# A change to a kernel

A Trainium2 kernel in raw Bass. Each change is traced through the code before it is run; then its result is given, and at the end why.

## The inputs

From the reference program:

~~~python
kernel_name = 'mk_prb_d1_jaxref_r8_855086'
_drawn_inputs = setup_inputs
def setup_inputs(seed: int=0):
    np.random.seed(seed)
    _w = jnp.asarray
    def _L0_attn_setup():
        import jax, jax.numpy as jnp
        import numpy as np
        DIM = 128
        NUM_HEADS = 16
        key = jax.random.key(seed)
        k_x, k_qw, k_qb, k_pw, k_pb = jax.random.split(key, 5)
        x = jax.random.normal(k_x, (2, 256, DIM), dtype=jnp.float32)
        s = 1.0 / np.sqrt(DIM)
        qkv_w = jax.random.uniform(k_qw, (3 * DIM, DIM), minval=-s, maxval=s, dtype=jnp.float32)
        qkv_b = jax.random.uniform(k_qb, (3 * DIM,), minval=-s, maxval=s, dtype=jnp.float32)
        proj_w = jax.random.uniform(k_pw, (DIM, DIM), minval=-s, maxval=s, dtype=jnp.float32)
        proj_b = jax.random.uniform(k_pb, (DIM,), minval=-s, maxval=s, dtype=jnp.float32)
        return {'x': x, 'qkv_w': qkv_w, 'qkv_b': qkv_b, 'proj_w': proj_w, 'proj_b': proj_b}
    _L0_attn_in = _L0_attn_setup()
    def _L0_ffn_setup():
        import jax, jax.numpy as jnp
        import numpy as np
        B, T, D, H, E, TOPK = (2, 256, 128, 512, 8, 2)
        def sq_relu(x):
            return jnp.square(jax.nn.relu(x))
        key = jax.random.key(seed)
        ks = jax.random.split(key, 6)
        s = 0.02
        return {'x': jax.random.normal(ks[0], (B, T, D), dtype=jnp.float32), 'W_router': jax.random.normal(ks[1], (D, E), dtype=jnp.float32) * s, 'W_up': jax.random.normal(ks[2], (E, D, H), dtype=jnp.float32) * s, 'W_down': jax.random.normal(ks[3], (E, H, D), dtype=jnp.float32) * s, 'W_sh_up': jax.random.normal(ks[4], (D, H), dtype=jnp.float32) * s, 'W_sh_down': jax.random.normal(ks[5], (H, D), dtype=jnp.float32) * s}
    _L0_ffn_in = _L0_ffn_setup()
    _d = {'L0_attn_x': _L0_attn_in['x'], 'L0_attn_qkv_w': _L0_attn_in['qkv_w'], 'L0_attn_qkv_b': _L0_attn_in['qkv_b'], 'L0_attn_proj_w': _L0_attn_in['proj_w'], 'L0_attn_proj_b': _L0_attn_in['proj_b'], 'L0_ffn_W_router': _L0_ffn_in['W_router'], 'L0_ffn_W_up': _L0_ffn_in['W_up'], 'L0_ffn_W_down': _L0_ffn_in['W_down'], 'L0_ffn_W_sh_up': _L0_ffn_in['W_sh_up'], 'L0_ffn_W_sh_down': _L0_ffn_in['W_sh_down']}
    _x0 = _d['L0_attn_x']
    _d['L0_attn_x'] = jax.random.normal(jax.random.fold_in(jax.random.key(seed), 1), (16, 256, 128), dtype=_x0.dtype)
    del _x0
    return _d
def setup_inputs(seed=0):
    import zlib
    import numpy as np
    out = dict(_drawn_inputs(seed))
    spreads = {}
    factors = {'L0_ffn_W_router': 3.229, 'L0_ffn_W_up': 3.105, 'L0_ffn_W_down': 2.84}
    for name, (base, spread) in spreads.items():
        noise = np.random.default_rng([zlib.crc32(name.encode()), seed]).standard_normal(out[name].shape)
        drawn = base * np.exp(spread * noise) if base else spread * noise
        out[name] = jnp.asarray(drawn.astype(out[name].dtype))
    for name, factor in factors.items():
        out[name] = (out[name] * factor).astype(out[name].dtype)
    return out
~~~

## The kernel

This version passes the check below. Parts that the changes do not touch are left out, as marked.

~~~python
from contextlib import ExitStack
import concourse.bass as bass
from concourse import mybir
F32 = mybir.dt.float32
F32R = mybir.dt.float32r
I32 = mybir.dt.int32
ALU = mybir.AluOpType
ACT = mybir.ActivationFunctionType
AX_X = mybir.AxisListType.X
P = 128
B, T, D = 16, 256, 128
NH, HD = 16, 8
QUADS, LANES = 4, 4
TT = T // P
TILES = B * TT
E, H = 8, 512
# ... lines 17 to 21 left out
VW = 32
ONE = 2 * HD
CHUNK = 4
CHUNKS = TILES // CHUNK
# ... lines 26 to 29 left out
PAIRS = TILES + E - 1
NT = 2 * PAIRS
LATE = FFNS - 4
ROUTED_AT = 9
TURN = {(-2, 3): 1, (-2, 5): 2, (-1, 0): 3, (-1, 2): 4, (-1, 4): 5, (-1, 6): 6, (-1, 7): 7}
# ... lines 35 to 40 stand in the diff
EARLY = 1
ADDED = [(b, j) for b in range(ROUTED_AT + 1, ROUTED_AT + 5) for j in (1, 4, 7)] + [(B - 2, 2), (B - 1, 1)]
ADD = {s: c for c, s in enumerate(ADDED)}
# ... lines 44 to 46 left out
WIDE = 256
FILL = {(-2, 3): 22, (-1, 0): 16}
def build(nc, x, wqkvT, bqkv, wprojT, bproj, w_router, w_up, w_down, w_sup, w_sdown, slots, results, out):
    with ExitStack() as ctx:
        tagged = nc.dram_tensor("tagged", (NT * P, ROW), F32, kind="Internal").ap()
        answers = nc.dram_tensor("answers", (W * P + NT * P, D), F32, kind="Internal").ap()
        def sb(name, shape, dt=F32):
            return ctx.enter_context(nc.sbuf_tensor(name, shape, dt))
        def bank(name, n=1):
            return ctx.enter_context(nc.psum_tensor(name, [P, 512 * n], F32))
        def sem(name):
            return ctx.enter_context(nc.semaphore(name))
        X = sb("X", [P, TILES, ROW])
        xT_hi = sb("xT_hi", [P, B * T], F32R)
        xT_lo = sb("xT_lo", [P, B * T], F32R)
        up_hi = sb("up_hi", [P, H], F32R)
        up_lo = sb("up_lo", [P, H], F32R)
        block_w = sb("block_w", [P, 4, H])
        block_hi = sb("block_hi", [P, 2, H], F32R)
        block_lo = sb("block_lo", [P, 2, H], F32R)
        block_relu = sb("block_relu", [P, 2, 2 * T])
        down_w = sb("down_w", [P, FFNS, HC, D])
        w_hi = sb("w_hi", [P, E + 3 * D], F32R)
        w_lo = sb("w_lo", [P, E + 3 * D], F32R)
        wv_hi, wv_lo = (w[:, E:E + D] for w in (w_hi, w_lo))
        wqk_hi, wqk_lo = (w[:, E + D:].rearrange("p (n d) -> p n d", n=2) for w in (w_hi, w_lo))
        wproj = sb("wproj", [P, D])
        wrouter = sb("wrouter", [P, E])
        ident = sb("ident", [P, P])
        bias = sb("bias", [P, 2])
        bias_rows = sb("bias_rows", [P, 2 * D])
# ... lines 78 to 92 left out
        pair_hi = sb("pair_hi", [P, 2, P], F32R)
        pair_lo = sb("pair_lo", [P, 2, P], F32R)
# ... lines 95 to 102 stand in the diff
        k_bands = sb("k_bands", [P, BANDS, QUADS, T], F32R)
        v_ones = sb("v_ones", [P, 2, TT, NH * VW])
        probs = sb("probs", [P, 4, 1024])
        maxes = sb("maxes", [P, 2, TT, LANES, 2])
        max_rows = sb("max_rows", [8, 2, T], F32R)
        out_raw = sb("out_raw", [P, 2, T])
        recips = sb("recips", [P, 2, 2 * TT * LANES])
# ... lines 110 to 118 stand in the diff
        xs = [a.rearrange("p (k d) -> p k d", d=ROW) for a in
# ... lines 120 to 127 stand in the diff
            return down_w[:, LATE:].rearrange("p e c d -> p (e c d)")[:, k * w:k * w + w].rearrange("p (t e) -> p t e", e=E)
        sbank = bank("sbank", 2)
        tbank = bank("tbank", 2)
        obank = bank("obank")
        pbank = bank("pbank")
        wbank = bank("wbank")
        fbank = bank("fbank")
# ... lines 135 to 147 left out
        v_ones_set = sem("v_ones_set")
# ... lines 149 to 153 left out
        bias_ready = sem("bias_ready")
# ... lines 155 to 160 left out
        pooled_ready = sem("pooled_ready")
        chunk_turned = sem("chunk_turned")
# ... lines 163 to 168 stand in the diff
        expert_starts_ready = sem("expert_starts_ready")
        selectors_ready = sem("selectors_ready")
        same_ready = sem("same_ready")
        later_ready = sem("later_ready")
        tile_sums_done = sem("tile_sums_done")
        tile_sums_kept = sem("tile_sums_kept")
        counts_kept = sem("counts_kept")
        chosen_ready = sem("chosen_ready")
# ... lines 177 to 191 left out
        result_ready = sem("result_ready")
# ... lines 193 to 198 left out
        resid_biased = sem("resid_biased")
        qk_projected = sem("qk_projected")
# ... lines 201 to 207 stand in the diff
        relu_ready = sem("relu_ready")
        hidden0_ready = sem("hidden0_ready")
        hidden1_ready = sem("hidden1_ready")
        batch_projected = sem("batch_projected")
# ... lines 212 to 219 left out
        values_done = sem("values_done")
# ... lines 221 to 229 left out
        def wait(eng, s, n):
            if n > 0:
                eng.wait_ge(s, n)
# ... lines 233 to 254 left out
        def _(sp):
# ... lines 256 to 265 left out
            sp.dma_start(rawsh, w_sup).then_inc(shared_up_loaded, 16)
            tokens(3, 20, 26)
            tokens(4, 26, 32)
            sp.dma_start(down_w[:, 0], w_sdown.rearrange("(c p) d -> p c d", p=P)).then_inc(shared_down_loaded, 16)
            rows_of = wprojT.rearrange("(n g q d) c -> n q g d c", n=2, g=2, q=LANES)
            for n in range(2):
                for q in range(LANES):
                    for g in range(2):
                        to = 64 * n + 16 * q + HD * g
                        sp.dma_start(wproj[to:to + HD], rows_of[n, q, g]).then_inc(weights_loaded[4], 16)
            sp.wait_ge(bands_set, 2)
            def residual(b):
                sp.dma_start(resid[:, b % 2, :].rearrange("p (t d) -> p t d", t=TT),
                             xv[:, b * TT:b * TT + TT, :]).then_inc(resid_loaded[b % 2], 16)
            def place(c, dst, src, part):
# ... lines 281 to 287 stand in the diff
                place(c, q_bands, part_hi[:, r, 0, :], 0)
# ... lines 289 to 295 stand in the diff
                sp.wait_ge(max_rows_ready, 2 * c + n + 1)
                sp.dma_start(q_bands[TOP::32, c % BANDS, 2 * n:2 * n + 2, :].bitcast(F32),
                             max_rows[:, n, :].bitcast(F32)).then_inc(maxes_placed[n], 16)
            def store(c):
                if c < LAST:
                    sp.wait_ge(batch_final, c + 1)
                else:
                    sp.wait_ge(late_final, c - LAST + 1)
                sp.dma_start(ov[:, c * TT:c * TT + TT, :], X[:, c * TT:c * TT + TT, 0:D]).then_inc(stored, 16)
            def gather(c):
                wait(sp, batch_final, c - RING + 1)
                rows_ = answers[0:W * P, :].rearrange("(p w) d -> p w d", w=W)
                sp.dma_start(gathered[:, c % RING], rows_[:, c * 2 * TT:(c + 1) * 2 * TT, :]).then_inc(rows_gathered[c % RING], 16)
# ... lines 309 to 336 left out
            def routed():
# ... lines 338 to 353 left out
                sp.wait_ge(batch_added, ROUTED_AT)
# ... lines 355 to 363 left out
            for b in ITERATIONS:
                body(b)
                if b in (1, 2, 4, 5):
                    if b == 4:
                        sp.wait_ge(places_ready, 2)
# ... lines 369 to 374 stand in the diff
                    routed()
            for c in range(LAST + 1, B):
                store(c)
            sp.wait_ge(stored, 16 * B)
        @block.gpsimd
        def _(pool):
            nc.gpsimd.memset(ident[:], 0.0).then_inc(ident_ready, 1)
# ... lines 382 to 385 left out
            nc.gpsimd.memset(v_ones[:], 0.0).then_inc(v_ones_set, 1)
# ... lines 387 to 395 stand in the diff
                nc.gpsimd.iota(tags[:], pattern=[[1, 2], [2, TILES]], base=-W * P, channel_multiplier=W,
# ... lines 397 to 399 left out
                nc.gpsimd.iota(block_index[:], pattern=[[1, PAIRS]], base=0, channel_multiplier=0,
                               allow_small_or_imprecise_dtypes=True).then_inc(selectors_ready, 1)
            def add_bias(b):
                pool.wait_ge(resid_loaded[b % 2], 16 * (b // 2 + 1))
                x2 = resid[:, b % 2, :].rearrange("p (t d) -> p t d", t=TT)
                nc.gpsimd.tensor_tensor(x2, x2, bias_rows[:, D:].unsqueeze(1).to_broadcast([P, TT, D]),
                                        ALU.add).then_inc(resid_biased, 1)
# ... lines 407 to 446 left out
            def split(src):
                nc.gpsimd.tensor_copy(up_hi[:], src).then_inc(up_hi_ready, 1)
                pool.wait_ge(up_hi_ready, 1)
                nc.gpsimd.tensor_tensor(up_lo[:], src, up_hi[:].bitcast(F32), ALU.subtract).then_inc(up_lo_ready, 1)
# ... lines 451 to 460 left out
            for h in range(2):
# ... lines 462 to 469 stand in the diff
                ins.then_inc(pool_link, 1)
                pool.wait_ge(pool_link, links[0])
            def place():
# ... lines 473 to 476 left out
                for k in range(2):
# ... lines 478 to 482 left out
                    nc.gpsimd.tensor_tensor(tags[:, k, :], tags[:, k, :], chosen_rows[:, 2, :], ALU.subtract).then_inc(tags_set, 1)
                    pool.wait_ge(places_ready, k + 1)
# ... lines 485 to 491 stand in the diff
                    add_bias(b)
                if b == FIRST[0]:
                    place()
                    pool.wait_ge(slots_zeroed, 32)
                for j in range(SLOTS):
                    if b > 1 and j == 3:
                        add_bias(b)
                    if (b, j) >= FIRST and sent < 2 * TILES:
                        after_scores(b, j)
                        dispatch(sent)
                        sent += 1
                    if (b, j) in ADD:
                        add_rows(ADD[b, j])
                if b == ROUTED_AT:
                    for p in range(-1, PAIRS + 1):
                        routed_step(p)
        @block.scalar
        def _(act):
            def high_part(c):
                act.wait_ge(chunk_turned, c + 1)
                nc.scalar.activation(xT_hi[:, 512 * c:512 * c + 512], t_half[c % 2], ACT.Copy).then_inc(xT_hi_ready, 1)
# ... lines 513 to 515 left out
            def standardise(c):
                for t in range(CHUNK * c, CHUNK * c + CHUNK):
                    ins = nc.scalar.activation(X[:, t, 0:D], X[:, t, 0:D], ACT.Identity, bias=norms[:, 2, t:t + 1],
                                               scale=norms[:, 1, t:t + 1])
# ... lines 520 to 536 left out
            nc.scalar.activation(bias_rows[:], wbank[:, 128:384], ACT.Copy).then_inc(bias_ready, 1)
            act.wait_ge(bias_ready, 1)
            def after(b):
                if b == -2:
# ... lines 541 to 544 left out
                    act.dma_start(dst[:, 0:4 * some].rearrange("p (n w) -> p n w", w=some),
                                  src.unsqueeze(1).to_broadcast([P, 4, some])).then_inc(slots_zeroed, 16)
# ... lines 547 to 570 stand in the diff
                nc.scalar.activation(out_raw[:, n], obank[:, n * T:n * T + T], ACT.Copy).then_inc(out_kept, 1)
            def keep_maxima(c, n):
                act.wait_ge(maxes_turned, 2 * c + n + 1)
                wait(act, maxes_placed[n], 16 * c)
                a = T * (1 - n)
                nc.scalar.activation(max_rows[:, n, :], wbank[0:8, a:a + T], ACT.Copy).then_inc(max_rows_ready, 1)
            def keep_attn_T(c, with_maxima):
# ... lines 578 to 580 left out
                wait(act, batch_projected, c)
# ... lines 582 to 600 stand in the diff
                    if A:
                        act.wait_ge(scores_T_done, b * SLOTS + j + 1)
                        wait(act, values_done, b * QUADS + j // 2 - 1)
                        nc.scalar.activation(probs[:, j % 4, :], tbank[:], ACT.Exp, scale=SCALE).then_inc(exps_ready, 1)
                    if j == 0 and A:
# ... lines 606 to 618 stand in the diff
                        keep_output(b, 0)
                    if j == 4 and F:
                        keep_attn_T(b - 1, N)
                    if j == 4 and N:
# ... lines 623 to 628 stand in the diff
                    act.wait_ge(s, n)
            def step(p, i, c):
                if has(p + 1):
                    act.wait_ge(block_w_loaded[(c + 1) % 4], i * 16 + ((c + 1) // 4 + 1) * 16)
                    wait_any(block_up_done, p * 2)
                    nc.scalar.activation(block_hi[:, (c + 1) % 2, :], block_w[:, (c + 1) % 4, :], ACT.Copy).then_inc(block_hi_ready, 1)
                if has(p):
                    for k in range(2):
                        act.wait_ge(block_up_done, p * 2 + (k + 1))
                        wait_any(block_squared, p * 2 + (k - 1))
                        nc.scalar.activation(block_relu[:, k, :], (t_half, (wbank[:], fbank[:]))[c % 2][k], ACT.Relu).then_inc(block_relu_ready, 1)
                if has(p + 1):
                    act.wait_ge(pair_turned, p + 2)
                    nc.scalar.activation(pair_hi[:].rearrange("p k d -> p (k d)"), s_half[0][:, 0:2 * P],
                                         ACT.Copy).then_inc(pair_hi_ready, 1)
                if has(p - 1):
# ... lines 645 to 647 left out
                    nc.scalar.activation(ys[:, 2 * r:2 * r + 2, :].rearrange("p k d -> p (k d)"), pbank[:, 0:2 * D],
                                         ACT.Copy).then_inc(result_ready, 1)
            for b in ITERATIONS:
# ... lines 651 to 656 stand in the diff
            chain = [0]
# ... lines 658 to 661 left out
            def statistics(t0, t1):
# ... lines 663 to 670 left out
                nc.vector.tensor_scalar(norms[:, 0, t0:t1], mean_var[:, t0:t1, 1], EPS, None, ALU.add).then_inc(variances_ready, 1)
# ... lines 672 to 687 left out
            def low_part(c):
                dve.wait_ge(xT_hi_ready, c + 1)
                cols = slice(512 * c, 512 * c + 512)
# ... lines 691 to 736 left out
            def choose(j):
# ... lines 738 to 743 left out
                def first(k):
                    link(nc.vector.tensor_reduce(chosen_rows[:, 2, :], work, AX_X, ALU.max))
                    link(nc.vector.tensor_tensor(table(1 + k), work, bc(chosen_rows[:, 2, :]), ALU.is_equal))
# ... lines 747 to 753 stand in the diff
                    best(0, p)
                if j == 3:
                    first(0)
                if j == 4:
                    link(nc.vector.scalar_tensor_tensor(out=rest, in0=table(1), scalar=-2.0, in1=p, op0=ALU.mult, op1=ALU.add))
                if j == 5:
# ... lines 760 to 766 stand in the diff
                if j == 8:
                    link(nc.vector.tensor_scalar(chosen_rows[:, 2, :], chosen_rows[:, 2, :], 1e-6, None, ALU.add))
# ... lines 769 to 773 left out
            def place(j):
# ... lines 775 to 782 left out
                if j == 1:
# ... lines 784 to 787 left out
                    nc.vector.tensor_scalar(tile_counts[:, 4, 1:E], ends[:, 0:E - 1], float(2 * P), None, ALU.mult).then_inc(expert_starts_ready, 1)
# ... lines 789 to 791 left out
                if j >= 2:
                    for e in ((0, 1, 2), (3, 4), (5, 6))[j - 2]:
                        link(nc.vector.scalar_tensor_tensor(out=block_expert[:], in0=block_index[:], scalar=ends[0:1, e:e + 1],
                                                            in1=block_expert[:], op0=ALU.is_ge, op1=ALU.add))
# ... lines 796 to 809 stand in the diff
                wait(dve, maxes_turned, 2 * (c - 1) + g // 2 + 1)
                nc.vector.tensor_reduce(maxes[:, g // 2, :, 2 * pair:2 * pair + 2, g % 2].rearrange("p t q -> p q t"),
                                        sbank[:].rearrange("p (q t k) -> p q t k", q=2, t=TT), AX_X, ALU.max,
                                        negate=True).then_inc(maxes_ready, 1)
# ... lines 814 to 832 stand in the diff
                m = wbank[:, 0:TT * P].rearrange("p (t q c) -> p t q c", t=TT, q=LANES)
                nc.vector.reciprocal(recips[:, n, :].rearrange("p (t q g) -> p t q g", t=TT, q=LANES), m[:, :, :, ONE::HD]).then_inc(recips_ready, 1)
# ... lines 835 to 842 left out
            def add_batch(c):
                dve.wait_ge(batch_projected, c + 1)
# ... lines 845 to 869 left out
            def body(b):
                F, A, N, Q = has_end(b), has_values(b), has_maxima(b), has_projections(b)
                for j in range(SLOTS):
# ... lines 873 to 882 left out
                    if (b, j) in FINAL:
# ... lines 884 to 899 stand in the diff
                        add_batch(b - 1)
# ... lines 901 to 903 left out
            def step(p, i, c):
                if has(p + 1):
                    dve.wait_ge(block_hi_ready, p + 2)
                    nc.vector.tensor_tensor(block_lo[:, (c + 1) % 2, :], block_w[:, (c + 1) % 4, :],
                                            block_hi[:, (c + 1) % 2, :].bitcast(F32), ALU.subtract).then_inc(block_lo_ready, 1)
# ... lines 909 to 930 left out
        def _(pe):
            def three(o, lh, ll, rh, rl):
                nc.tensor.matmul(o, lh, rl, start=True, stop=False)
                nc.tensor.matmul(o, ll, rh, start=False, stop=False)
                return nc.tensor.matmul(o, lh, rh, start=False, stop=True)
            def transposed(c):
# ... lines 937 to 940 left out
                else:
                    pe.wait_ge(pooled_ready, c + 1 - (CHUNKS - POOLED))
                wait(pe, xT_lo_ready, c - 1)
                for t in range(CHUNK):
                    ins = nc.tensor.transpose(t_half[c % 2][:, t * P:t * P + P], X[:, CHUNK * c + t, 0:D], ident[:])
                ins.then_inc(chunk_turned, 1)
# ... lines 947 to 959 stand in the diff
            for qk in range(2):
                a = 1024 + D * qk
# ... lines 962 to 964 left out
            fill(6)
# ... lines 966 to 1009 stand in the diff
                    if c == 0:
                        pe.wait_ge(counts_kept, 1)
                else:
                    pe.wait_ge(relu_ready, 2 * c + 1)
# ... lines 1014 to 1017 left out
            def down_and_project(c, t):
                pe.wait_ge(hidden0_ready, c + 1)
                pe.wait_ge(hidden1_ready, c + 1)
# ... lines 1021 to 1058 left out
                ins.then_inc(attn_turned, 1)
            def values(c, g):
# ... lines 1061 to 1066 stand in the diff
                for kt in range(TT):
                    for q in range(LANES):
# ... lines 1069 to 1072 left out
                ins.then_inc(values_done, 1)
            def scores(b, j):
                N, A = has_maxima(b), has_values(b)
# ... lines 1076 to 1103 left out
            def body(b):
                F, A, N, Q = has_end(b), has_values(b), has_maxima(b), has_projections(b)
                for j in range(SLOTS):
                    if b == -1 and j == 0:
                        pe.wait_ge(v_ones_set, 2)
                        pe.wait_ge(weights_loaded[4], 16 * NH)
# ... lines 1110 to 1113 left out
                    if j == 0:
                        if A:
                            wait(pe, attn_ready, 2 * b - 1)
# ... lines 1117 to 1119 left out
                        if F:
                            values(b - 1, 3)
# ... lines 1122 to 1129 stand in the diff
                            up(b - 1, 0)
                        if b == B - 1:
# ... lines 1132 to 1143 left out
                    if j == 3:
                        if F and A:
# ... lines 1146 to 1153 stand in the diff
                        if N:
                            if b == 0:
# ... lines 1156 to 1163 left out
                    if j == 6 and A:
# ... lines 1165 to 1167 left out
                            pe.wait_ge(max_rows_ready, 2 * b + 3)
                        turn(b, 0)
# ... lines 1170 to 1176 stand in the diff
                        route(ROUTE[b, j])
            def wait_any(s, n):
# ... lines 1179 to 1182 left out
            def step(p, i, c):
# ... lines 1184 to 1199 left out
                if has(p - 1):
                    wait_any(result_ready, p - 1)
# ... lines 1202 to 1208 left out
                if has(p + 1):
                    pe.reg_load(experts[(c - 1) % 2], block_down[0:1, bass.ds(p + 1, 1)])
# ... lines 1211 to 1218 stand in the diff
                pe.wait_ge(block_expert_ready, 2)
                pe.wait_ge(down_loaded, 16 * E)
                steps(step, pe)
            for b in ITERATIONS:
                body(b)
                if b == -1:
                    pe.wait_ge(xT_lo_ready, CHUNKS)
# ... lines 1226 to 1246 left out
~~~

## The check

Each version is built for the chip and then run in the instruction-level simulator with its race detector on. The run must end, and the outputs must be finite and agree with the reference within bounds. A version can fail by a data race, a semaphore race, a deadlock, NaN or inf, wrong values, a read of memory that it has not written, or a refusal by the build. The simulator fills memory that was never written with NaN and refuses most reads of bytes that still belong to an earlier tile.

## Change 1, to the kernel above

~~~diff
--- before.py
+++ after.py
@@ -35,6 +35,8 @@
 ROUTE = {(-2, 2): 0, (-1, 1): 1, (-1, 3): 2, (-1, 4): 3, (-1, 5): 4, (-1, 7): 5, (0, 0): 6, (0, 1): 7}
 CHOOSE = {(0, 3): (0, 1), (0, 4): (2,), (0, 5): (3,), (0, 6): (4,), (0, 7): (5,), (1, 0): (6,), (3, 0): (7,), (3, 3): (8,), (3, 5): (9,), (3, 6): (10,)}
 PLACE = {(1, 2): 0, (1, 3): 1, (2, 2): 2, (3, 2): 3, (4, 2): 4}
+PROJECT = {(c - 2, 1) if c < 3 else (0, 3): (c, (0, 1)) for c in range(4)}
+PROJECT.update({(c - 3, 1 + 2 * qk): (c, (qk,)) for c in range(4, B) for qk in range(2)})
 FIRST = (1, 6)
 W = 2 * TILES
 ROW = D + 1
@@ -95,8 +97,12 @@
         gathered = sb("gathered", [P, RING, 2 * TT, D])
         resid = sb("resid", [P, 2, TT * D])
         early = sb("early", [P, EARLY, TT * D])
-        later = sb("later", [P, 2, TILES * E])
+        later = sb("later", [P, 2, TILES * E], F32R)
         same = sb("same", [P, E])
+        same_once = sb("same_once", [P, E], F32R)
+        sel = sb("sel", [P, 2, P], F32R)
+        chosen = sb("chosen", [P, TILES, E], F32R)
+        tile_sums = sb("tile_sums", [P, 2, P], F32R)
         part_hi = sb("part_hi", [P, 2, 2, T], F32R)
         part_lo = sb("part_lo", [P, 2, 2, T], F32R)
         q_bands = sb("q_bands", [P, BANDS, QUADS, T], F32R)
@@ -110,9 +116,10 @@
         attn = sb("attn", [P, TT, D])
         attn_T = sb("attn_T", [P, T])
         relu_T = sb("relu_T", [P, 2 * T])
+        relu_T1 = sb("relu_T1", [P, 2 * T])
         hidden_T = sb("hidden_T", [P, HC, T])
+        v_late = sb("v_late", [P, B - 10, TT * (E + D)])
         rows = probs[0:1].rearrange("p a b -> p (a b)")
-        sel = gathered[:, 0, 0:2, :]
         rawsh = out_raw[:].rearrange("p n t -> p (n t)")
         wst = gathered[:, 1].rearrange("p a d -> p (a d)")[:, 0:3 * D]
         homes = gathered[:, 1:3].rearrange("p r a d -> p (r a d)")
@@ -120,8 +127,16 @@
               (homes[:, 0:2 * ROW], homes[:, 2 * ROW:4 * ROW], homes[:, 4 * ROW:6 * ROW], relu_T[:, 0:2 * ROW])]
         hr = probs[:, 0:2].rearrange("p r (c m) -> p r c m", c=HC)
         ys = gathered[:, 0]
+        def v_home(c):
+            w = TT * (E + D)
+            if c < 7:
+                a = block_w[:].rearrange("p r h -> p (r h)")[:, c * w:c * w + w]
+            elif c < 10:
+                a = block_relu[:].rearrange("p r h -> p (r h)")[:, (c - 7) * w:(c - 6) * w]
+            else:
+                a = v_late[:, c - 10, :]
+            return a.rearrange("p (t w) -> p t w", t=TT)
         last_hidden = block_w[:].rearrange("p r (c m) -> p (r c) m", m=T)[:, 0:HC]
-        tile_sums = gathered[:, 0, 2:4, :]
         counts = down_w[:, LATE:].rearrange("p e c d -> p (e c d)")[:, 6 * TILES * E:7 * TILES * E + E]
         def table(k):
             w = TILES * E
@@ -163,6 +178,7 @@
         xT_hi_ready = sem("xT_hi_ready")
         xT_lo_ready = sem("xT_lo_ready")
         logits_ready = sem("logits_ready")
+        v_kept = sem("v_kept")
         exp_logits_ready = sem("exp_logits_ready")
         dve_link = sem("dve_link")
         pool_link = sem("pool_link")
@@ -201,7 +217,6 @@
         qk_hi_ready = sem("qk_hi_ready")
         qk_lo_ready = sem("qk_lo_ready")
         bands_placed = [sem("bands_placed0"), sem("bands_placed1")]
-        v_projected = sem("v_projected")
         v_ready = sem("v_ready")
         attn_turned = sem("attn_turned")
         attn_T_ready = sem("attn_T_ready")
@@ -281,7 +296,7 @@
                 sp.dma_start(dst[part::4, c % BANDS, :, :].bitcast(F32), src.bitcast(F32)).then_inc(bands_placed[c % 2], 16)
             def bands(c):
                 r = c % 2
-                sp.wait_ge(qk_hi_ready, c + 1)
+                sp.wait_ge(qk_hi_ready, 2 * c + 2)
                 if c == 1:
                     sp.wait_ge(slots_zeroed, 32)
                 wait(sp, scores_T_done, (c - BANDS + 1) * SLOTS)
@@ -289,7 +304,7 @@
                 place(c, q_bands, part_hi[:, r, 0, :], 2)
                 place(c, k_bands, part_hi[:, r, 1, :], 0)
                 place(c, k_bands, part_hi[:, r, 1, :], 1)
-                sp.wait_ge(qk_lo_ready, c + 1)
+                sp.wait_ge(qk_lo_ready, 2 * c + 2)
                 place(c, q_bands, part_lo[:, r, 0, :], 1)
                 place(c, k_bands, part_lo[:, r, 1, :], 2)
             def maxima(c, n):
@@ -369,6 +384,7 @@
                     for e in {1: range(2), 2: range(2, 4), 4: range(4, 6), 5: range(6, 8)}[b]:
                         sp.dma_start(down_w[:, e + 1], w_down[e].rearrange("(c p) d -> p c d", p=P)).then_inc(down_loaded, 16)
                 if b == 6:
+                    sp.wait_ge(v_ready, 7)
                     for q in range(4):
                         load_w(q, q)
                 if b == ROUTED_AT:
@@ -387,9 +403,9 @@
             pool.wait_ge(v_ones_set, 1)
             nc.gpsimd.memset(v_ones[:].rearrange("p r t (h c) -> p (r t h) c", c=VW)[:, :, ONE:ONE + 1], 1.0).then_inc(v_ones_set, 1)
             def selectors():
-                nc.gpsimd.memset(sel, 1.0).then_inc(selectors_ready, 1)
+                nc.gpsimd.memset(sel[:].bitcast(F32), 1.0).then_inc(selectors_ready, 1)
                 pool.wait_ge(selectors_ready, 1)
-                nc.gpsimd.affine_select(out=sel[:, 0, :], in_=sel[:, 0, :], compare_op=ALU.is_gt, fill=0.0, base=0,
+                nc.gpsimd.affine_select(out=sel[:, 0, :], in_=sel[:, 0, :].bitcast(F32), compare_op=ALU.is_gt, fill=0.0, base=0,
                                         pattern=[[1, P]], channel_multiplier=-1).then_inc(selectors_ready, 1)
                 nc.gpsimd.iota(tile_starts[:], pattern=[[2 * P, TILES]], base=0, channel_multiplier=0,
                                allow_small_or_imprecise_dtypes=True).then_inc(selectors_ready, 1)
@@ -462,8 +478,9 @@
                 nc.gpsimd.tensor_copy(later[:, h, 0:TILES * E].rearrange("p (t e) -> p t e", e=E),
                                       same[:].unsqueeze(1).to_broadcast([P, TILES, E])).then_inc(later_ready, 1)
                 pool.wait_ge(later_ready, 2 * h + 1)
-                nc.gpsimd.affine_select(out=later[:, h, 0:TILES * E], in_=later[:, h, 0:TILES * E], compare_op=ALU.is_gt, fill=0.0,
+                nc.gpsimd.affine_select(out=later[:, h, 0:TILES * E], in_=later[:, h, 0:TILES * E].bitcast(F32), compare_op=ALU.is_gt, fill=0.0,
                                         base=-P * h, pattern=[[1, TILES * E]], channel_multiplier=-1).then_inc(later_ready, 1)
+            nc.gpsimd.tensor_copy(same_once[:], same[:]).then_inc(later_ready, 1)
             links = [0]
             def link(ins):
                 links[0] += 1
@@ -485,7 +502,22 @@
                     pool.wait_ge(tags_set, k + 3)
                 nc.gpsimd.tensor_copy(X[:, :, D:ROW], tags[:, 0, :].unsqueeze(2)).then_inc(tags_set, 1)
                 pool.wait_ge(tags_set, 5)
+            def hidden0(c):
+                pool.wait_ge(relu_ready, 2 * c + 1)
+                wait(pool, batch_projected, c)
+                nc.gpsimd.tensor_tensor(hidden_T[:, 0:2, :].rearrange("p c m -> p (c m)"), relu_T[:], relu_T[:],
+                                        ALU.mult).then_inc(hidden0_ready, 1)
+            def keep_values(c):
+                pool.wait_ge(v_kept, c + 1)
+                wait(pool, values_done, (c - 1) * QUADS)
+                nc.gpsimd.tensor_tensor(
+                    v_ones[:, c % 2, :, :].rearrange("p t (h c) -> p t h c", c=VW)[:, :, :, 0:HD],
+                    v_home(c)[:, :, E:].rearrange("p t (h d) -> p t h d", d=HD),
+                    bias_rows[:, 0:D].rearrange("p (h d) -> p h d", d=HD).unsqueeze(1).to_broadcast([P, TT, NH, HD]),
+                    ALU.add).then_inc(v_ready, 1)
             pool.wait_ge(bias_ready, 1)
+            pool.wait_ge(v_ones_set, 2)
+            keep_values(0)
             sent = 0
             for b in range(B):
                 if b < 2:
@@ -547,24 +579,29 @@
                     act.dma_start(dst[:, 4 * some:], src[:, 0:all_ - 4 * some]).then_inc(slots_zeroed, 16)
             def routing(b, j):
                 if (b, j) == (0, 2):
-                    act.wait_ge(logits_ready, CHUNKS)
-                    nc.scalar.activation(table(0).rearrange("p t e -> p (t e)"), fbank[:, 0:TILES * E], ACT.Exp,
-                                         scale=-1.0).then_inc(exp_logits_ready, 1)
-                    act.wait_ge(exp_logits_ready, 1)
+                    act.wait_ge(v_kept, B)
+                    for c0, c1, a in ((0, 7, block_w), (7, 10, block_relu), (10, B, v_late)):
+                        n = (c1 - c0) * TT
+                        a = a[:].rearrange("p r h -> p (r h)")[:, 0:n * (E + D)].rearrange("p (t w) -> p t w", t=n)
+                        nc.scalar.activation(table(0)[:, c0 * TT:c1 * TT, :], a[:, :, 0:E], ACT.Exp, scale=-1.0).then_inc(exp_logits_ready, 1)
+                    act.wait_ge(exp_logits_ready, 3)
                     nc.scalar.activation(table(0), table(0), ACT.Identity, bias=1.0).then_inc(exp_logits_ready, 1)
                 if (b, j) == (1, 0):
                     act.wait_ge(tile_sums_done, 1)
-                    nc.scalar.activation(tile_sums.rearrange("p h d -> p (h d)"), fbank[:, 0:2 * P], ACT.Copy).then_inc(tile_sums_kept, 1)
+                    nc.scalar.activation(tile_sums[:].rearrange("p h d -> p (h d)"), fbank[:, 0:2 * P], ACT.Copy).then_inc(tile_sums_kept, 1)
                 if (b, j) == (1, 1):
                     act.wait_ge(counted, 1)
                     nc.scalar.activation(counts, fbank[:, 0:TILES * E + E], ACT.Copy).then_inc(counts_kept, 1)
-            def high_qk(c):
-                act.wait_ge(qk_projected, c + 1)
+            def keep_route(c):
+                for h, b in enumerate((fbank, obank)):
+                    act.wait_ge(logits_ready, 2 * c + h + 1)
+                    nc.scalar.activation(v_home(2 * c + h), b[:].rearrange("p (t w) -> p t w", t=TT)[:, :, 0:E + D],
+                                         ACT.Copy).then_inc(v_kept, 1)
+            def high_qk(c, qk):
+                act.wait_ge(qk_projected, 2 * c + 2)
                 wait(act, bands_placed[c % 2], 96 * (c // 2))
-                for qk in range(2):
-                    ins = nc.scalar.activation(part_hi[:, c % 2, qk, :], pbank[:, qk * T:qk * T + T], ACT.Identity,
-                                               bias=bias[:, qk:qk + 1])
-                ins.then_inc(qk_hi_ready, 1)
+                nc.scalar.activation(part_hi[:, c % 2, qk, :], pbank[:, qk * T:qk * T + T], ACT.Identity,
+                                     bias=bias[:, qk:qk + 1]).then_inc(qk_hi_ready, 1)
             def keep_output(c, n):
                 act.wait_ge(values_done, c * QUADS + 2 * n + 2)
                 wait(act, out_turned, 2 * (c - 1) + n + 1)
@@ -582,19 +619,12 @@
                 nc.scalar.activation(attn_T[:], wbank[:, 0:T], ACT.Copy).then_inc(attn_T_ready, 1)
             def relu(c, n):
                 act.wait_ge(up_done, 2 * c + n + 1)
-                if n == 0:
-                    wait(act, hidden1_ready, c)
-                else:
-                    act.wait_ge(hidden0_ready, c + 1)
-                nc.scalar.activation(relu_T[:], fbank[:], ACT.Relu).then_inc(relu_ready, 1)
+                wait(act, (hidden0_ready, hidden1_ready)[n], c)
+                nc.scalar.activation((relu_T, relu_T1)[n][:], fbank[:], ACT.Relu).then_inc(relu_ready, 1)
             def last_relu(n):
                 act.wait_ge(last_up_done, n + 1)
                 nc.scalar.activation(last_hidden[:, 2 * n:2 * n + 2, :].rearrange("p c m -> p (c m)"), s_half[n],
                                      ACT.Relu).then_inc(last_relu_ready, 1)
-            def square(c):
-                act.wait_ge(relu_ready, 2 * c + 1)
-                wait(act, batch_projected, c)
-                nc.scalar.activation(hidden_T[:, 0:2, :].rearrange("p c m -> p (c m)"), relu_T[:], ACT.Square).then_inc(hidden0_ready, 1)
             def body(b):
                 F, A, N, Q = has_end(b), has_values(b), has_maxima(b), has_projections(b)
                 for j in range(SLOTS):
@@ -606,13 +636,15 @@
                         keep_maxima(b, 1)
                     if j == 1 and F:
                         keep_output(b - 1, 1)
-                    if j == 1 and Q:
-                        high_qk(b + 2)
+                    if j == 1 and b < 1:
+                        for qk in range(2):
+                            high_qk(b + 2, qk)
+                    if j in (5, 6) and (b, 3) in PROJECT:
+                        high_qk(b + 3, j - 5)
                     if j in (1, 3) and b == B - 1:
                         last_relu(j // 2)
                     if j == 2 and F and A:
                         relu(b - 1, 0)
-                        square(b - 1)
                     if j == 3 and F and A:
                         relu(b - 1, 1)
                     if j == 5 and A:
@@ -623,6 +655,8 @@
                         keep_maxima(b + 1, 0)
                     if (b, j) in TURN:
                         prepare(TURN[b, j])
+                    if (b, j) in ROUTE:
+                        keep_route(ROUTE[b, j])
                     routing(b, j)
             def wait_any(s, n):
                 if not isinstance(n, int) or n > 0:
@@ -651,6 +685,7 @@
                 body(b)
                 after(b)
                 if b == ROUTED_AT:
+                    act.wait_ge(v_ready, 10)
                     steps(step, act)
         @block.vector
         def _(dve):
@@ -747,7 +782,7 @@
                 if j == 0:
                     for e in range(E):
                         nc.vector.memset(rank[:, e:e + 1], float(E - e))
-                    dve.wait_ge(exp_logits_ready, 2)
+                    dve.wait_ge(exp_logits_ready, 4)
                 if j == 1:
                     link(nc.vector.reciprocal(p, p))
                 if j == 2:
@@ -760,7 +795,7 @@
                     best(1, rest)
                 if j == 6:
                     first(1)
-                    nc.vector.tensor_tensor(table(5), table(1), table(2), ALU.add).then_inc(chosen_ready, 1)
+                    nc.vector.tensor_tensor(chosen[:], table(1), table(2), ALU.add).then_inc(chosen_ready, 1)
                 if j == 7:
                     dve.wait_ge(places_ready, 2)
                     link(nc.vector.tensor_tensor(chosen_rows[:, 2, :], chosen_rows[:, 0, :], chosen_rows[:, 1, :], ALU.add))
@@ -796,14 +831,12 @@
                 if j == 4:
                     nc.vector.tensor_scalar(block_down[:], block_expert[:], 1.0, float(H), ALU.add, ALU.mult).then_inc(block_expert_ready, 1)
                     nc.vector.tensor_scalar(block_up[:], block_expert[:], float(P), None, ALU.mult).then_inc(block_expert_ready, 1)
-            def low_qk(c):
-                dve.wait_ge(qk_hi_ready, c + 1)
+            def low_qk(c, qk):
+                dve.wait_ge(qk_hi_ready, 2 * c + 2)
                 dve.wait_ge(bias_ready, 1)
-                for qk in range(2):
-                    ins = nc.vector.scalar_tensor_tensor(
-                        out=part_lo[:, c % 2, qk, :], in0=pbank[:, qk * T:qk * T + T], scalar=bias[:, qk:qk + 1],
-                        in1=part_hi[:, c % 2, qk, :].bitcast(F32), op0=ALU.add, op1=ALU.subtract)
-                ins.then_inc(qk_lo_ready, 1)
+                nc.vector.scalar_tensor_tensor(
+                    out=part_lo[:, c % 2, qk, :], in0=pbank[:, qk * T:qk * T + T], scalar=bias[:, qk:qk + 1],
+                    in1=part_hi[:, c % 2, qk, :].bitcast(F32), op0=ALU.add, op1=ALU.subtract).then_inc(qk_lo_ready, 1)
             def row_maxima(c, j):
                 g, pair = j // 2, j % 2
                 dve.wait_ge(scores_done, c * SLOTS + j + 1)
@@ -814,19 +847,12 @@
             def hidden1(c):
                 dve.wait_ge(relu_ready, 2 * c + 2)
                 wait(dve, batch_projected, c)
-                nc.vector.tensor_tensor(hidden_T[:, 2:4, :].rearrange("p c m -> p (c m)"), relu_T[:], relu_T[:],
+                nc.vector.tensor_tensor(hidden_T[:, 2:4, :].rearrange("p c m -> p (c m)"), relu_T1[:], relu_T1[:],
                                         ALU.mult).then_inc(hidden1_ready, 1)
             def last_squares(n):
                 o = last_hidden[:, 2 * n:2 * n + 2, :].rearrange("p c m -> p (c m)")
                 dve.wait_ge(last_relu_ready, n + 1)
                 nc.vector.tensor_tensor(o, o, o, ALU.mult).then_inc(last_squared, 1)
-            def keep_values(c):
-                dve.wait_ge(v_projected, c + 1)
-                nc.vector.tensor_tensor(
-                    v_ones[:, c % 2, :, :].rearrange("p t (h c) -> p t h c", c=VW)[:, :, :, 0:HD],
-                    pbank[:, 0:2 * D].rearrange("p (t h d) -> p t h d", t=TT, d=HD),
-                    bias_rows[:, 0:D].rearrange("p (h d) -> p h d", d=HD).unsqueeze(1).to_broadcast([P, TT, NH, HD]),
-                    ALU.add).then_inc(v_ready, 1)
             def normalise(c, n):
                 dve.wait_ge(out_turned, 2 * c + n + 1)
                 wait(dve, attn_turned, c)
@@ -884,16 +910,21 @@
                         first_expert(FINAL[b, j])
                     if divmod(b * SLOTS + j - 1, SLOTS) in FINAL:
                         second_expert(FINAL[divmod(b * SLOTS + j - 1, SLOTS)])
-                    if j == 2 and Q:
-                        low_qk(b + 2)
+                    if j == 2 and b < 1:
+                        for qk in range(2):
+                            low_qk(b + 2, qk)
+                    if j == 0 and b > 0 and Q and b != ROUTED_AT + 1:
+                        for qk in range(2):
+                            low_qk(b + 2, qk)
+                    if j == 7 and b == ROUTED_AT:
+                        for qk in range(2):
+                            low_qk(b + 3, qk)
                     if j == 3 and F:
                         normalise(b - 1, 1)
                     if j in (2, 4) and b == B - 1:
                         last_squares(j // 2 - 1)
                     if j == 4 and F and A:
                         hidden1(b - 1)
-                    if j == 5 and N:
-                        keep_values(b + 1)
                     if j == 6 and A:
                         normalise(b, 0)
                     if j == 7 and F:
@@ -947,13 +978,16 @@
             def route(c):
                 pe.wait_ge(wrouter_split, 1)
                 pe.wait_ge(xT_lo_ready, c + 1)
-                for t in range(CHUNK * c, CHUNK * c + CHUNK):
-                    cols = slice(t * P, t * P + P)
-                    ins = three(fbank[:, t * E:t * E + WIDE], xT_hi[:, cols], xT_lo[:, cols], w_hi[:, 0:WIDE], w_lo[:, 0:WIDE])
-                ins.then_inc(logits_ready, 1)
-            def fill(n):
+                for h, b in enumerate((fbank, obank)):
+                    wait(pe, v_kept, 2 * c + h - 1)
+                    for t in range(TT):
+                        a = (2 * c + h) * T + t * P
+                        cols = slice(a, a + P)
+                        ins = three(b[:, t * WIDE:t * WIDE + WIDE], xT_hi[:, cols], xT_lo[:, cols], w_hi[:, 0:WIDE], w_lo[:, 0:WIDE])
+                    ins.then_inc(logits_ready, 1)
+            def fill(n, to=obank):
                 for _ in range(n):
-                    nc.tensor.matmul(obank[:, 0:P], ident[:], ident[:], start=True, stop=True)
+                    nc.tensor.matmul(to[:, 0:P], ident[:], ident[:], start=True, stop=True)
             pe.wait_ge(ident_ready, 2)
             fill(11)
             pe.wait_ge(bias_spread, 1)
@@ -966,44 +1000,33 @@
             transposed(0)
             fill(7)
             pe.wait_ge(wqk_split, 1)
-            chosen = table(5).rearrange("p t e -> p (t e)")
+            all_chosen = chosen[:].rearrange("p t e -> p (t e)")
             def sum_tiles():
                 pe.wait_ge(chosen_ready, 1)
                 pe.wait_ge(selectors_ready, 4)
                 for h in range(2):
-                    ins = nc.tensor.matmul(fbank[:, h * P:h * P + P], chosen[:, h * P:h * P + P], sel[:, 1, :], start=True, stop=True)
+                    ins = nc.tensor.matmul(fbank[:, h * P:h * P + P], all_chosen[:, h * P:h * P + P], sel[:, 1, :], start=True, stop=True)
                 ins.then_inc(tile_sums_done, 1)
             def count():
                 pe.wait_ge(tile_sums_kept, 1)
-                pe.wait_ge(later_ready, 4)
+                pe.wait_ge(later_ready, 5)
                 n = TILES * E
-                nc.tensor.matmul(fbank[:, 0:n], sel[:, 0, :], chosen, start=True, stop=False)
+                nc.tensor.matmul(fbank[:, 0:n], sel[:, 0, :], all_chosen, start=True, stop=False)
                 for h in range(2):
                     nc.tensor.matmul(fbank[:, 0:n], tile_sums[:, h, :], later[:, h, 0:n], start=False, stop=h == 1)
                 for h in range(2):
-                    ins = nc.tensor.matmul(fbank[:, n:n + E], tile_sums[:, h, :], same[:], start=h == 0, stop=h == 1)
+                    ins = nc.tensor.matmul(fbank[:, n:n + E], tile_sums[:, h, :], same_once[:], start=h == 0, stop=h == 1)
                 ins.then_inc(counted, 1)
             def tokens_T(c):
                 cols = slice(c * T, c * T + T)
                 return xT_hi[:, cols], xT_lo[:, cols]
-            def project(c):
+            def project(c, parts):
                 pe.wait_ge(xT_lo_ready, c // 2 + 1)
-                wait(pe, v_ready, c - 1)
-                if c == ROUTED_AT + 3:
-                    pe.wait_ge(result_ready, PAIRS)
-                for qk in range(2):
-                    ins = three(pbank[:, qk * T:qk * T + T], wqk_hi[:, qk, :], wqk_lo[:, qk, :], *tokens_T(c))
-                ins.then_inc(qk_projected, 1)
-            def project_values(c):
-                if c + 1 < B:
-                    pe.wait_ge(qk_lo_ready, c + 2)
-                else:
-                    pe.wait_ge(v_ready, c)
-                h, l = tokens_T(c)
-                for t in range(TT):
-                    s = slice(t * P, t * P + P)
-                    ins = three(pbank[:, t * D:t * D + D], h[:, s], l[:, s], wv_hi, wv_lo)
-                ins.then_inc(v_projected, 1)
+                for qk in parts:
+                    wait(pe, qk_lo_ready, 2 * c)
+                    if c == ROUTED_AT + 4:
+                        pe.wait_ge(result_ready, PAIRS)
+                    three(pbank[:, qk * T:qk * T + T], wqk_hi[:, qk, :], wqk_lo[:, qk, :], *tokens_T(c)).then_inc(qk_projected, 1)
             def up(c, n):
                 if n == 0:
                     wait(pe, batch_added, c)
@@ -1061,6 +1084,8 @@
                 pe.wait_ge(exps_ready, c * SLOTS + 2 * g + 2)
                 if g == 0:
                     pe.wait_ge(v_ready, c + 1)
+                    if c == 0:
+                        pe.wait_ge(v_kept, B)
                     wait(pe, out_kept, 2 * c)
                 if g == 2:
                     pe.wait_ge(out_kept, 2 * c + 1)
@@ -1122,8 +1147,8 @@
                         if b == 1:
                             sum_tiles()
                     if j == 1:
-                        if Q:
-                            project(b + 2)
+                        if (b, j) in PROJECT:
+                            project(*PROJECT[b, j])
                         if b == 1:
                             count()
                         if F and A:
@@ -1146,8 +1171,8 @@
                             up(b - 1, 1)
                         if b == B - 1:
                             last_up(1)
-                        if N:
-                            project_values(b + 1)
+                        if (b, j) in PROJECT:
+                            project(*PROJECT[b, j])
                     if j == 4:
                         if F:
                             turn_attn(b - 1)
@@ -1170,7 +1195,9 @@
                         values(b, 2)
                     if j == 7 and F and A:
                         down_and_project(b - 1, 1)
-                    fill(FILL.get((b, j), 0))
+                    if (b, j) in FILL:
+                        pe.wait_ge(bias_ready, 1)
+                        fill(FILL[b, j], wbank)
                     if (b, j) in TURN:
                         transposed(TURN[b, j])
                     if (b, j) in ROUTE:
@@ -1211,8 +1238,7 @@
             def routed():
                 pe.wait_ge(maxes_ready, (ROUTED_AT + 2) * SLOTS)
                 pe.wait_ge(exps_ready, (ROUTED_AT + 1) * SLOTS)
-                pe.wait_ge(qk_lo_ready, ROUTED_AT + 3)
-                pe.wait_ge(v_ready, ROUTED_AT + 2)
+                pe.wait_ge(qk_lo_ready, 2 * (ROUTED_AT + 4))
                 pe.wait_ge(attn_ready, 2 * ROUTED_AT + 1)
                 pe.wait_ge(max_rows_ready, 2 * ROUTED_AT + 3)
                 pe.wait_ge(batch_added, ROUTED_AT)
~~~

### Trace

1. The diff in order.
- Constants: `PROJECT` maps (b, j) to (batch, parts).
- Buffers: `later` becomes F32R. `same_once`, `sel`, `chosen`, `tile_sums`, `relu_T1` and `v_late` are new. `v_home(c)` lays 272-float pieces into `block_w`, `block_relu` and `v_late`.
- Semaphores: `v_kept` is added and `v_projected` removed. `qk_projected`, `qk_hi_ready` and `qk_lo_ready` now count two per batch, and `logits_ready` two per route.
- SP: `bands` waits for 2c+2. The block at b == 6 waits for `v_ready` 7.
- GpSimd: bitcasts in the selectors; `same_once`; new functions `hidden0` and `keep_values`; one call `keep_values(0)` before the loop.
- ScalarE: exponentials read from `v_home`; new `keep_route`; `high_qk` per part; `relu` writes two buffers; `square` is removed.
- VectorE: `low_qk` per part and moved; `hidden1` reads `relu_T1`; `keep_values` is removed with its call.
- TensorE: `route` writes `fbank` and `obank`; `project` by parts; `project_values` removed; `fill` to `wbank`; `routed` waits changed.

2. `v_home` sizes. TT*(E+D) = 2*136 = 272 floats. Batches 0 to 6 take 7*272 = 1904 of 2048 floats in `block_w`. Batches 7 to 9 take 816 of 1024 in `block_relu`. Batches 10 to 15 take six rows of `v_late`. All are inside. The new buffers come to about 11.7 KB per partition; RING, BANDS and others are left out, so the total cannot be formed.

3. `route` and `keep_route`. Do the bank reuses line up? `wait(pe, v_kept, 2 * c + h - 1)`: for c=0 there is no wait. For c=1 h=0 it needs 1, the copy of `fbank` from c=0; h=1 needs 2, the copy of `obank`. For c=7 it needs 13 and 14, from `keep_route(6)` at ScalarE (0, 0). `logits_ready` 2c+h+1 matches two increments per route. `values(0, 0)` waits `v_kept` B = 16 before taking `obank`. This closes on those waits.

4. `pbank` turns. Batch 3 is projected at (0, 3) after `qk_lo_ready` 6, given by `low_qk(2)` at (0, 2). Its high parts run at ScalarE (0, 5) and (0, 6) and its low parts at VectorE (1, 0), reaching 8. `project(4, (0,))` at (1, 1) waits for 8. Batch 12 is projected at b=9, its low parts run at (9, 7), and the total is 26 = 2*(ROUTED_AT + 4), what `routed` waits for. Batch 13 at b=10 waits for `result_ready` PAIRS. The last, batch 15, is projected at b=12 and its low parts run at (13, 0). `high_qk` waits for both parts and `low_qk` for both high parts, so the three engines take the bank in turn, as the Trainium skill's PSUM page asks by bank.

5. `fill` in `wbank`. It runs at (-2, 3) and (-1, 0) after `bias_ready` 1, which follows ScalarE's read of `wbank[:, 128:384]`. The next printed writers of `wbank` are on TensorE. Some lines are left out; nothing printed conflicts.

6. F32R operands. `sel`, `chosen`, `tile_sums`, `later` and `same_once` are now F32R on both sides of each matmul. `later_ready` counts four from the loop and one from `same_once`: `count` waits for 5. The values are 0, 1 or small counts. `exp_logits_ready` is three Exp plus one Identity = 4, as `choose(0)` waits. This closes.

7. Who runs the moved work? The removed `square(b - 1)` was the printed increment of `hidden0_ready`. Its replacement is `hidden0(c)` on GpSimd. The removed VectorE call `keep_values(b + 1)` at j == 5 was the printed increment of `v_ready`; its replacement is `keep_values(c)` on GpSimd. Where are they called?

8. The GpSimd program after the definitions: `pool.wait_ge(bias_ready, 1)`, `pool.wait_ge(v_ones_set, 2)`, `keep_values(0)`, `sent = 0`, `for b in range(B):`. The hunk ends at `if b < 2:`, original line 491. Original lines 492 to 512 are printed with no gap: `add_bias(b)`, `if b == FIRST[0]:`, `place()`, the wait on `slots_zeroed`, the loop over j with `add_bias`, `after_scores`, `dispatch` and `add_rows`, the `routed_step` loop, then `@block.scalar`. None calls `hidden0` or `keep_values`. Could a helper such as `after_scores` call them? Its body is left out, hence unchanged, and in the version before, GpSimd had no such functions. The hunk's count, 7 lines becoming 22, equals the 15 printed additions, so nothing is hidden there.

9. Consequence for `v_ready`. One call gives the value 1. TensorE at b=0 runs `values(0, 0)`, whose `pe.wait_ge(v_ready, c + 1)` needs 1 and passes. At b=1, `values(1, 0)` needs 2, and nothing printed increments `v_ready` again. TensorE stops there. SP's `sp.wait_ge(v_ready, 7)` and ScalarE's `act.wait_ge(v_ready, 10)` could not be met either.

10. Consequence for `hidden0_ready`. `down_and_project(0, t)` in b=1 runs `pe.wait_ge(hidden0_ready, c + 1)`, needing 1. The value is 0 for ever. This is a second independent stop, later in the same iteration. `relu(1, 0)` at ScalarE would wait for it as well.

11. Could anything fail sooner? Up to b=1 the paths checked are routing, the projections and the counts, and they close. With `keep_values(0)`, the operands are all in SBUF, so GpSimd's lack of PSUM access is respected; it waits for `v_kept` 1, and `v_ones` has its zeros and ones through `v_ones_set` 2. Slot 0 of `v_ones` has no earlier reader. A refusal over the total space cannot be excluded, since sizes are left out.

12. Weighing: two semaphores lose their producers for every batch after the first, or for all batches. TensorE hangs on every schedule at b=1, waiting for `v_ready` 2, before any output depends on missing data. The forecast is a run that does not end.

Verdict before the run: it deadlocks (chance of passing: 3 in 100).

### Result

The version deadlocked.

~~~text
DeadlockException: Deadlock detected!
simulate(): machine quiescent with 5 timeline(s) still parked — deadlock:
  The program has branches, so an instruction said to be still to come may never run.
  Core 0: PE is stuck at I-4588 (EventSemaphore, just before kernel.py:1096): v_ready (Sem190) is 1 and must be >= 2. Everything found on this core that adds to it has run; PL I-680 (TensorTensor, kernel.py:513) is the last in program order.
  Core 0: DVE is stuck at I-3168 (EventSemaphore, just before kernel.py:844): scores_done (Sem201) is 19 and must be >= 20. PE I-4604 (Matmult, kernel.py:1118) would add 1, but comes 15 instructions after I-4588, where PE is stuck; 108 more instructions would add to it.
  Core 0: SP is stuck at I-125 (DMACopy, kernel.py:312): max_rows_ready (Sem207) is 4 and must be >= 5. ACT I-1931 (Activation, kernel.py:613) would add 1, but comes 8 instructions after I-1919, where ACT is stuck; 27 more instructions would add to it.
  Core 0: PL is stuck at I-718 (RegisterMove, just before kernel.py:434): scores_T_done (Sem203) is 11 and must be >= 15. PE I-4606 (Matmult, kernel.py:1123) would add 1, but comes 17 instructions after I-4588, where PE is stuck; 116 more instructions would add to it.
  Core 0: ACT is stuck at I-1919 (EventSemaphore, just before kernel.py:634): scores_T_done (Sem203) is 11 and must be >= 12. PE I-4606 (Matmult, kernel.py:1123) would add 1, but comes 17 instructions after I-4588, where PE is stuck; 116 more instructions would add to it.
~~~

## Trying a fix

Steps 7 to 9 found this fault: PE is held at `v_ready` 1, needing 2, since `keep_values(0)` is the only call. Step 10's missing `hidden0` calls would stop PE next. A repair must supply `keep_values` 1 to 15 and `hidden0` 0 to 14 on GpSimd.

~~~diff
--- before.py
+++ after.py
@@ -527,4 +527,8 @@
                     pool.wait_ge(slots_zeroed, 32)
                 for j in range(SLOTS):
+                    if b > 0 and j == 2:
+                        hidden0(b - 1)
+                    if b + 1 < B and j == 5:
+                        keep_values(b + 1)
                     if b > 1 and j == 3:
                         add_bias(b)
~~~

The calls bring `v_ready` to 16 and `hidden0_ready` to 15. `keep_values(b + 1)` stands before the next batch's values, and `hidden0(b - 1)` waits only for work ScalarE issues at j == 2, before the GpSimd wait at (1, 6). SP's 7 and ScalarE's 10 are met before the routed steps. The remaining risk is a cycle through left-out gather waits in `add_rows`, or a race that the hang hid; a pass is more likely than not. Chance of passing: 80 in 100.

The patched version passed the check.

The patched version passed in the simulator (it was not run on a chip), so the added calls complete and close the hang. The patch cures the fault and keeps both jobs on GpSimd. It makes each GpSimd dispatch at `j == 2` from b = 2 stand behind `hidden0`. The forecast's "waits only for work ScalarE issues" is false: `hidden0` also has `wait(pool, batch_projected, c)`.

## Why change 1 failed

A `wait_ge` ends only when enough increments come, and an increment comes only from an instruction that is issued. That rule is in the code: each call of `keep_values` or `hidden0` adds one. Before the change, VectorE called `keep_values(b + 1)` at `j == 5` and ScalarE called `square(b - 1)` straight after `relu(b - 1, 0)`, so the counts grew with the batches. A chip would be harmed too: the Trainium skill's page on debugging hangs names unsatisfiable semaphore waits as a cause of hangs (not run).

The trace in hindsight. The trace's forecast of a deadlock was right. Steps 7, 8 and 9 decided it, and they hold.

Step 10's "`relu(1, 0)` at ScalarE would wait for it as well" holds as the conditional it is: `wait(act, (hidden0_ready, hidden1_ready)[n], c)` needs 1 there, and the call comes at b = 2, which the failing run never reaches. The second stop, `hidden0_ready` at 0, was not reached by that run either; the patched version supplies the increments that it lacked.

Steps 2 and 5 rested partly on left-out lines. The failing version was built and ran until it hung, so the space doubt of step 11 is closed.

To carry over. When a change moves work that increments a semaphore to another engine, check that the new function is called for every trip whose count a wait needs, and not only defined or called once before the loop.
